# A change to a kernel

A Trainium2 kernel in raw Bass. Each change is traced through the code before it is run; then its result is given, and at the end why.

## The inputs

From the reference program:

~~~python
kernel_name = 'mk_decoder_preln_d1_seqx_r8_d85b9a'
~~~

The reference program's inputs, by name, type and shape:

~~~text
x: float32 [16, 56, 128]
ctx_1024: float32 [16, 1500, 128]
fside_BxS2_0: float32 [16, 1500]
L0_attn_qkv_w: float32 [384, 128]
L0_attn_qkv_b: float32 [384]
L0_attn_proj_w: float32 [128, 128]
L0_attn_proj_b: float32 [128]
L0_xattn_Wq: float32 [128, 128]
L0_xattn_Wk: float32 [128, 128]
L0_xattn_Wv: float32 [128, 128]
L0_xattn_Wo: float32 [128, 128]
L0_ffn_Wg: float32 [128, 32]
L0_ffn_W1: float32 [32, 128, 64]
L0_ffn_W2: float32 [32, 64, 128]
L0_ffn_W3: float32 [32, 128, 64]
L0_ffn_Ws1: float32 [128, 128]
L0_ffn_Ws2: float32 [128, 128]
L0_ffn_Ws3: float32 [128, 128]
~~~

## The kernel

This version passes the check below. Parts that the changes do not touch are left out, as marked.

~~~python
from contextlib import ExitStack
import numpy as np
import concourse.bass as bass
from concourse import mybir
from concourse.alu_op_type import AluOpType as ALU
F32 = mybir.dt.float32
F16 = mybir.dt.float16
U32 = mybir.dt.uint32
ACT = mybir.ActivationFunctionType
AX = mybir.AxisListType
B, S, D, H = 16, 56, 128, 16
HD = D // H
NKEY, KT = 1500, 12
KP = NKEY // KT
T = B * S
TT = T // 128
# ... lines 17 to 25 left out
CAP = 4 * T * TOPK // NE
# ... lines 27 to 30 left out
EPS = 1e-5
HALF = T // 2
NFIRST, NREST = 4, 4 * (G - 1)
PARTS = [((0, 4), (4, B)), ((0, 4), (4, B // 2), (B // 2, B))]
# ... lines 35 to 51 stand in the diff
    if not isinstance(r, int) and c < 1:
        return misc_index(r, c + 3, use) - 3 * len(MISC)
    i = 3 * r + c if isinstance(r, int) else c
    n = BEFORE_LOOP + sum(used(0, j, u) for j in range(-2, i) for u in MISC)
    n += [u for u in MISC if used(0, i, u)].index(use)
    return n if isinstance(r, int) else n + 3 * len(MISC) * r
def batch_index(r, c, use):
    return misc_index(r, c - 2, use)
def early(r, c):
    return isinstance(r, int) and 3 * r + c < EARLY
def self_uses(j):
    return [u for u, lag in (("tr", 3), ("sel", 2)) if 0 <= j - lag < B] + ["out"] * (j == OUT_STEP)
def self_index(r, c, use):
    j = 2 * r + c if isinstance(r, int) else c
    n = sum(len(self_uses(k)) for k in range(j)) + self_uses(j).index(use)
# ... lines 67 to 71 left out
def build(nc, x_d, ctx_d, bias_d, qkv_w, qkv_b, proj_w, proj_b, wq, wk, wv, wo,
          wg, w1, w2, w3, ws1, ws2, ws3, out_d):
    with ExitStack() as stack:
        sb = lambda n, s, d: stack.enter_context(nc.sbuf_tensor(n, s, d))
        sem = lambda n: stack.enter_context(nc.semaphore(n))
        ident = sb("ident", [128, 128], F32)
        identh = sb("identh", [128, 128], F16)
# ... lines 79 to 82 left out
        zero = sb("zero", [128, 1, 1], F32)
        ones_h = sb("ones_h", [128, 128], F16)
        before = sb("before", [128, 128], F16)
        pairsel = sb("pairsel", [64, NP, 2, HE], F16)
# ... lines 87 to 89 left out
        wt1 = sb("wt1", [128, 8, 128], F16)
        wt2 = sb("wt2", [128, 8, 128], F16)
        wk3 = sb("wk3", [128, 2, G, 3, 32], F16)
# ... lines 93 to 95 left out
        bv = sb("bv", [S, D], F32)
        bp = sb("bp", [128, D], F32)
        xs = sb("xs", [128, TT, D], F32)
        xn = sb("xn", [128, TT, D], F32)
# ... lines 100 to 103 left out
        xt1 = sb("xt1", [128, T], F16)
        xt2 = sb("xt2", [128, T], F16)
        q1 = sb("q1", [128, T], F16)
        q2 = sb("q2", [128, T], F16)
        attn = sb("attn", [128, T], F32)
        qs = sb("qs", [SELF_ROWS, B, H, S], F16)
        late = sb("late", [128, 2, T], F32)
        qd = [late[:].rearrange("p a t -> p (a t)").bitcast(F16).rearrange("p (b h q) -> p b h q", b=B, h=HG),
              sb("qd2", [128, B, HG, S], F16)[:]]
        xt32, yt = late[:, 0], late[:, 1]
        qsb = [sb(f"qsb{n}", [128, H, S], F16) for n in range(3)]
# ... lines 115 to 122 stand in the diff
        bh = sb("bh", [KP, B, KT], F16)
        bh32 = sb("bh32", [KP, B, KT], F32)
        bres = sb("bres", [KP, B, KT], F32)
        brow = sb("brow", [KT, B, KP], F16)
# ... lines 127 to 129 left out
        mrow = sb("mrow", [8, 112], F16)
        mself = sb("mself", [112, B, 8], F32)
        mrow_self = sb("mrow_self", [128, 112], F16)
        osb = sb("osb", [128, 224], F32)
        rec = sb("rec", [S, 4, 4], F32)
        tok = sb("tok", [128, D], F32)
        flat = lambda t, d, n, o=0: t[:].rearrange("p a b -> p (a b)").bitcast(d)[:, o:o + n]
        wf = [flat(ks[1], F32, 384, 384 * n).rearrange("p (a b) -> p a b", a=3) for n in range(NW)]
        wh = [flat(ks[2], F16, 768, 2048 + 768 * n).rearrange("p (h a b) -> p h a b", h=2, a=3) for n in range(NW)]
        u1_sb = [flat(v[1], F16, HALF, 2 * HALF * 2 + HALF * n) for n in range(2)]
        u2_sb = [flat(v[2], F16, HALF, 2 * HALF * 2 + HALF * n) for n in range(2)]
# ... lines 141 to 143 left out
        logit = flat(ctx[1], F32, 224).rearrange("p (j e) -> p j e", e=NE)
        prob = flat(ctx[1], F32, 224, 224).rearrange("p (j e) -> p j e", e=NE)
        chosen = flat(ctx[1], F32, 224, 448).rearrange("p (j e) -> p j e", e=NE)
        gate = flat(ctx[1], F32, 224, 672).rearrange("p (j e) -> p j e", e=NE)
        eq = flat(ctx[2], F32, 896).rearrange("p (j k e) -> p j k e", j=TT, k=TOPK)
        top8 = flat(ctx[2], F32, 56, 896).rearrange("p (j k) -> p j k", k=8)
        idx8 = flat(ctx[2], U32, 56, 960).rearrange("p (j k) -> p j k", k=8)
        idxf = flat(ctx[2], F32, 56, 1024).rearrange("p (j k) -> p j k", k=8)
        rmax = flat(ctx[2], F32, TT, 1088)
        rsum = flat(ctx[2], F32, TT, 1096)
        rrec = flat(ctx[2], F32, TT, 1104)
        chosen_h = flat(ks[2], F16, 224).rearrange("p (j e) -> p j e", e=NE)
        gpair = flat(ks[2], F16, 448, 256).rearrange("p (j e) -> p j e", e=64)
        gt = flat(ks[2], F16, T, 1024)[0:64]
# ... lines 158 to 199 left out
        mself_row = sem("mself_row")
        st_done = sem("st_done")
        exp_done = sem("exp_done")
# ... lines 203 to 209 stand in the diff
        o_psum = sem("o_psum")
        xb_ok = sem("xb_ok")
        x_ok = sem("x_ok")
        bias_step = sem("bias_step")
        bt_psum = sem("bt_psum")
        brow_ok = sem("brow_ok")
# ... lines 216 to 221 stand in the diff
        mrow_in = [sem(f"mrow_in{n}") for n in range(3)]
        mx_psum = sem("mx_psum")
        mx_read = sem("mx_read")
# ... lines 225 to 251 left out
        X = ((0, 512), (512, T))
# ... lines 253 to 258 left out
        def use_filled(r, c, use):
            if early(r, c):
                return prep_psum, len(PREP) * (3 * r + c) + PREP.index(use) + 1
            return misc_done, batch_index(r, c, use) + 1
        def use_read(r, c, use):
# ... lines 264 to 269 stand in the diff
            return ps[:, ((6, 0, 1) if 3 * r + c == 2 else (6, 4, 5))[j], :]
        block = stack.enter_context(nc.Block())
        @block.sync
        def _(sp):
# ... lines 274 to 282 left out
            sp.dma_start(bv[:], row(qkv_b[256:384]).to_broadcast([S, D])).then_inc(b_loaded, 16)
            sp.dma_start(bp[:], row(proj_b).to_broadcast([128, D])).then_inc(b_loaded, 16)
            sp.dma_start(wg_sb[:], wg).then_inc(b_loaded, 16)
            sp.dma_start(bcol[:], bias_d.rearrange("b (p t) -> p b t", t=KT)).then_inc(bias_loaded, 16)
            def load_ctx(r, c):
                if not live(r, c):
                    return
                if not isinstance(r, int) or 3 * r + c >= 3:
                    sp.wait_ge(ch_ok, 3 * r + c - 2)
                else:
                    sp.wait_ge(ctx_clear, 1)
                sp.dma_start(ctx[c % 3][0:KP], ctx_d[3 * r + c].rearrange("(p t) d -> p t d", t=KT)
# ... lines 295 to 300 stand in the diff
                    a = 1
                sp.wait_ge(qd_ok[k], 5 * n + 5 if k < 2 else 5)
                for g in range(G):
                    for row0, part in ((0, 0), (32, 0), (64, 1)):
                        sp.dma_start(qs[row0:row0 + 32, a:z, HG * g:HG * g + HG, :],
                                     qd[part][32 * g:32 * g + 32, a:z]).then_inc(qs_ok[k], 16)
            def key_stacks(r, c):
                n, b = c % 3, 3 * r + c
                for g in range(G):
                    sp.dma_start(ks[n][96:97, g, :].rearrange("o (t k) -> o t k", t=KT),
                                 brow[:, bass.ds(b, 1), :]).then_inc((rest_ok if g else first_ok)[n], 16)
                sp.wait_ge(*use_read(r, c, "K2"))
                for g in range(G):
                    for row0, part in ((0, 0), (32, 1), (64, 0)):
                        sp.dma_start(ks[n][row0:row0 + 32, g, :], k12[32 * g:32 * g + 32, part, :]
                                     ).then_inc((rest_ok if g else first_ok)[n], 16)
            def load_queries(r, c):
# ... lines 318 to 320 left out
                else:
                    sp.wait_ge(qs_ok[1], 2 * 12 * 16)
                    sp.wait_ge(qs_ok[2], 12 * 16)
# ... lines 324 to 338 stand in the diff
                for row0, part in ((0, 0), (32, 0), (64, 1)):
                    sp.dma_start(qsb[0][row0:row0 + 32, HG * g:HG * g + HG, :],
                                 qd[part][32 * g:32 * g + 32, 0]).then_inc(q0_ok[g], 16)
            query_stacks(1, 0)
            load_queries(0, 1)
            sp.wait_ge(st_done, B)
# ... lines 345 to 355 stand in the diff
                    sp.dma_start(qsb[(c + 1) % 3][97:98].rearrange("o (k h) q -> o k (h q)", k=8), mrow[:]
                                 ).then_inc(mrow_in[(c + 1) % 3], 16)
            iteration(0, -1)
# ... lines 359 to 365 stand in the diff
                iteration(4, c)
            def load_experts(n, a, b_, c_):
                for k, w in enumerate((a, b_, c_)):
# ... lines 369 to 371 left out
            sp.wait_ge(st_done, B + KT * (B - 2))
# ... lines 373 to 382 left out
            with sp.Fori(1, NP // NW, 1) as r:
# ... lines 384 to 393 left out
        def _(pool):
# ... lines 395 to 401 left out
            memset(zero[:], 0.0)
# ... lines 403 to 406 left out
            nc.gpsimd.tensor_copy(identh[:], ident[:]).then_inc(ident_ok, 1)
# ... lines 408 to 412 left out
            for n in range(3):
                last = memset(ctx[n][96:128], 0.0)
# ... lines 415 to 420 left out
                                        ).then_inc(rstd_ok, 1)
            def split_ctx(r, c):
                if not live(r, c):
# ... lines 424 to 438 stand in the diff
            step(memset(ks[2][96:ROWS].rearrange("p g k -> p (g k)").bitcast(F32), TWO_BIGS))
            split_ctx(0, 0)
            pool.wait_ge(ch_ok, 1)
# ... lines 442 to 473 left out
            with pool.Fori(1, 4, 1) as r:
# ... lines 475 to 478 left out
            def split_experts(u, n, it):
# ... lines 480 to 482 left out
                nc.gpsimd.tensor_tensor(wh[n][:, 0], wf[n][:], zero[:].to_broadcast([128, 3, 128]), ALU.add
                                        ).then_inc(wh_step, 1)
                pool.wait_ge(wh_step, u + 1)
                nc.gpsimd.tensor_tensor(wh[n][:, 1], wf[n][:], wh[n][:, 0], ALU.subtract
                                        ).then_inc(wh_ok, 1)
            rstd_of(2, 0)
            pool.wait_ge(st_done, B + KT * (B - 1))
# ... lines 490 to 492 left out
            with pool.Fori(1, NP // NW, 1) as r:
# ... lines 494 to 497 left out
        def _(pe):
            mm, tr = nc.tensor.matmul, nc.tensor.transpose
            pe.wait_ge(ident_ok, 1)
            pe.wait_ge(w_loaded, 6 * 16)
            for half in range(2):
                for n in range(4):
                    last = tr(ps[:, half, 128 * n:128 * n + 128], wnat[:, 4 * half + n], ident[:])
                last.then_inc(wt_psum, 1)
            def transpose_norm(n, half, bank, done):
                a, z = X[half]
                pe.wait_ge(xn_ok, TT * n + z // 128)
                for j in range(a // 128, z // 128):
                    last = tr(ps[:, bank, 128 * j - a:128 * j - a + 128], xn[:, j], ident[:])
                last.then_inc(done, 1)
            def project(weight, half, bank, done):
                cols = slice(HALF * half, HALF * half + HALF)
                split_matmul(ps[:, bank, 0:HALF], wt1[:, weight], wt2[:, weight],
                             xt1[:, cols], xt2[:, cols]).then_inc(done, 1)
            def out_project(n, half, out, done):
                a, z = X[half]
                for j in range(a // 128, z // 128):
# ... lines 519 to 542 stand in the diff
            def value_project(r, c, j):
                if early(r, c):
                    pe.wait_ge(*use_read(r, c, f"K{j}"))
                else:
# ... lines 547 to 556 stand in the diff
            pe.wait_ge(xt2_ok, 2)
            for half in range(2):
                project(SELF_W, half, 4 + half, q_psum)
            pe.wait_ge(b_loaded, 5 * 16)
# ... lines 561 to 574 left out
            def self_maxima(r):
                for k in range(4):
# ... lines 577 to 579 left out
                    for pair in range(8):
                        last = mm(ps[0:112, k, S * pair:S * pair + S],
                                  qs[0:96, bass.ds(b, 1), 2 * pair:2 * pair + 2, :].rearrange("p o h q -> p (o h q)"),
                                  kself[0:96, pair // 2, bass.ds(S * b, S)], start=True, stop=True)
# ... lines 584 to 590 stand in the diff
            for b in range(B):
# ... lines 592 to 610 stand in the diff
            pe.wait_ge(prep_read["V"], 6)
            def times_v(vt, pt, keys, first, last_):
                for quad in range(4):
                    mm(obank[32 * quad:32 * quad + 27, 0:168], vt[0:keys, 27 * quad:27 * quad + 27],
# ... lines 615 to 620 left out
            def pick_heads():
# ... lines 622 to 624 left out
                last.then_inc(misc_done, 1)
            def self_step(r, c):
                j, k = 2 * r + c, c % 2
                if self_live(r, c):
# ... lines 629 to 639 left out
                    mm(mbank[k][0:S, 0:D], xt1[:, tokens], wt1[:, SELF_W + 2], start=True, stop=False)
                    mm(mbank[k][0:S, 0:D], xt1[:, tokens], wt2[:, SELF_W + 2], start=False, stop=False)
                    mm(mbank[k][0:S, 0:D], xt2[:, tokens], wt1[:, SELF_W + 2], start=False, stop=True
                       ).then_inc(vself_psum, 1)
                if self_live(r, c - 3):
                    pe.wait_ge(misc_read, self_index(r, c, "tr"))
                    tr(misc[:, 0:128], tok[:], ident[:]).then_inc(misc_done, 1)
                if self_live(r, c - 1):
# ... lines 648 to 651 left out
                    times_v(v[2][:, 1 - k], p[1 - k], KP, True, True)
                if self_live(r, c - 2):
                    pe.wait_ge(misc_read, self_index(r, c, "sel"))
                    pe.wait_ge(o_read, j - 1)
                    pick_heads()
                if isinstance(r, int) and j == OUT_STEP:
                    pe.wait_ge(misc_read, self_index(r, c, "out"))
                    out_project(0, 0, misc, misc_done)
# ... lines 660 to 669 left out
            with pe.Fori(0, 5, 1) as r:
# ... lines 671 to 674 left out
            def router_logits(half, bank):
                a, z = TILES[half]
                pe.wait_ge(xt1_ok, 5 + half)
                for j in range(a, z):
                    last = mm(bank[:, NE * (j - a):NE * (j - a) + NE], xt32[:, 128 * j:128 * j + 128], wg_sb[:],
                              start=True, stop=True)
                return last
# ... lines 682 to 688 stand in the diff
                b, n = 3 * r + c + off, (c + off) % 3
                pair, part = k // 3, k % 3
                if isinstance(r, int) and b == 0 and k % 6 == 0:
                    pe.wait_ge(q0_ok[k // 6], 48)
                elif k == 0:
# ... lines 694 to 700 left out
                mm(mbank[k % 2][0:112, 0:CH], qsb[n][0:ROWS - 1, 2 * pair:2 * pair + 2].rearrange("p h q -> p (h q)"),
                   ks[n][0:ROWS - 1, pair // 2, CH * part:CH * part + CH], start=True, stop=True).then_inc(mx_psum, 1)
            def pv_tile(r, c, t):
                tile = B + KT * (3 * r + c) + t
                pe.wait_ge(exp_done, tile + 1)
                if t == 0:
# ... lines 707 to 720 stand in the diff
                        if tail(r, c, use) == "out":
                            out_project(1, 0, misc, misc_done)
                        if tail(r, c, use) == "norm":
                            transpose_norm(2, 0, 6, misc_done)
                        if tail(r, c, use) == "logits":
                            router_logits(0, misc).then_inc(misc_done, 1)
                        if use == "sel":
                            pe.wait_ge(o_read, B + 3 * r + c)
                            pick_heads()
                        elif use == "tr":
                            tr(misc[:, 0:128], tok[:], ident[:]).then_inc(misc_done, 1)
                        elif use == "mt":
                            pe.wait_ge(mcol_ok, 3 * r + c + 2)
                            tr(misc[0:8, 0:112], mcol[:], ident[0:112, 0:112]).then_inc(misc_done, 1)
                    if live(r, c):
                        if s == 0:
                            pe.wait_ge(mrow_in[c % 3], 16 * (r + c // 3 + 1))
                        pe.wait_ge(exp_done, B + KT * (3 * r + c) + s - 1)
                        for g in range(G):
                            last = mm(sbank[s % 2][0:KP, g // 2, 224 * (g % 2):224 * (g % 2) + 224],
                                      ks[c % 3][0:ROWS, g, KP * s:KP * s + KP],
# ... lines 742 to 745 left out
                    if live(r, c + off0):
                        max_chunk(r, c, off0, k0)
                    if s == 0 and live(r, c - 1):
                        pv_tile(r, c - 1, KT - 1)
                    if s > 0 and live(r, c):
                        pv_tile(r, c, s - 1)
                    if live(r, c + off1):
# ... lines 753 to 759 stand in the diff
            pe.wait_ge(prep_read["V"], 9)
            iteration(0, -1)
            pe.wait_ge(q2_ok, 4)
            iteration(0, 0)
            with pe.Fori(0, 4, 1) as r:
# ... lines 765 to 768 left out
            pe.wait_ge(misc_read, misc_index(4, 4, "tr") + 1)
# ... lines 770 to 772 left out
            def hidden(u, n, half, part):
                cols = slice(HALF * half, HALF * half + HALF)
                if part == 0 and not (isinstance(u, int) and u == 0):
                    pe.wait_ge(u_ok, 2 * u + half - 1)
                if part == 0 and half == 0:
                    pe.wait_ge(wh_ok, u + 1)
                return split_matmul(hb[half][part], wh[n][:, 0, part], wh[n][:, 1, part], xt1[:, cols], xt2[:, cols])
# ... lines 780 to 813 left out
            for j in range(TT):
                last = tr(ps[0:64, 5, :].bitcast(F16)[:, 128 * j:128 * j + 128], gpair[:, j], identh[:])
# ... lines 816 to 827 left out
            with pe.Fori(1, NP // NW, 1) as r:
# ... lines 829 to 833 left out
            for half, (a, z) in enumerate(OUT_TILES):
                pe.wait_ge(yt_ok, half + 1)
                for j in range(a, z):
                    last = tr(ps[:, half, 128 * (j - a):128 * (j - a) + 128], yt[:, 128 * j:128 * j + 128], ident[:])
                last.then_inc(yt_psum, 1)
        @block.scalar
        def _(act):
            A = nc.scalar.activation
            for half in range(2):
                act.wait_ge(wt_psum, half + 1)
                src = ps[:, half, :].rearrange("p (n e) -> p n e", n=4)
                if half == 0:
                    A(wk3[:, 0], src[:, SELF_W + 1].rearrange("p (g a c) -> p g a c", g=G, a=1).to_broadcast([128, G, 3, 32]),
# ... lines 847 to 849 left out
            def norm_out(n, half, bank, done, count):
                a, z = X[half]
                act.wait_ge(done, count)
                if n == 2:
                    A(xt32[:, a:z], ps[:, bank, 0:z - a], ACT.Copy)
                A(xt1[:, a:z], ps[:, bank, 0:z - a], ACT.Copy).then_inc(xt1_ok, 1)
# ... lines 856 to 882 left out
            def take_keys(r, c, j):
                act.wait_ge(*use_filled(r, c, f"K{j}"))
# ... lines 885 to 888 left out
                A(k12[:, 0, CH * j:CH * j + CH], use_bank(r, c, j)[:, 0:CH], ACT.Copy).then_inc(k1_ok, 1)
            def take_values(r, c, j):
                act.wait_ge(*use_filled(r, c, f"V{j}"))
                A(v[c % 3][0:KP, 4 * j:4 * j + 4, :].rearrange("p t (h e) -> p t h e", h=H)[:, :, :, 0:HD],
# ... lines 893 to 899 stand in the diff
                last = A(brow[:, 4 * k:4 * k + 4, :],
# ... lines 901 to 911 stand in the diff
                if self_live(r, c):
                    act.wait_ge(st_done, j + 1)
                    if not (isinstance(r, int) and j < 2):
# ... lines 915 to 917 left out
                if self_live(r, c - 3):
                    act.wait_ge(misc_done, self_index(r, c, "tr") + 1)
                    A(attn[:, bass.ds(S * (j - 3), S)], misc[:, 0:S], ACT.Copy).then_inc(misc_read, 1)
                if self_live(r, c - 1):
                    act.wait_ge(pv_done, j)
                    if self_live(r, c - 2):
                        act.wait_ge(misc_done, self_index(r, c, "sel") + 1)
# ... lines 925 to 935 left out
                self_step(0, c)
            with act.Fori(0, 5, 1) as r:
                for c in (3, 4):
# ... lines 939 to 949 stand in the diff
                i = 3 * r + c
                for s in range(KT):
                    use = MISC[s]
                    if used(r, c, use):
                        if tail(r, c, use) == "norm":
                            norm_out(2, 0, 6, misc_done, misc_index(r, c, use) + 1)
                        elif use[0] in "KV":
                            take[use[0]](r, c + 2, int(use[1]))
                        elif use == "tr":
                            act.wait_ge(misc_done, misc_index(r, c, use) + 1)
                            A(attn[:, bass.ds(S * (i - 1), S)], misc[:, 0:S], ACT.Copy).then_inc(misc_read, 1)
                        elif use == "mt":
                            act.wait_ge(misc_done, misc_index(r, c, use) + 1)
                            A(mrow[:], misc[0:8, 0:112], ACT.Copy, scale=1.0 / BIG).then_inc(misc_read, 1)
                    if live(r, c):
                        tile = B + KT * i + s
                        act.wait_ge(st_done, tile + 1)
                        act.wait_ge(pv_done, tile - 1)
                        A(p[s % 2][0:KP].rearrange("p (a c) -> p a c", a=2), sbank[s % 2][0:KP, :, 0:448],
                          ACT.Exp, scale=SCALE,
                          bias=bres[:, bass.ds(i, 1), s:s + 1].rearrange("p o t -> p (o t)")).then_inc(exp_done, 1)
                    if s == 0 and live(r, c - 1):
# ... lines 972 to 978 stand in the diff
            iteration(0, -1)
            second_queries(1, 2)
            iteration(0, 0)
            with act.Fori(0, 4, 1) as r:
# ... lines 983 to 1008 left out
            with act.Fori(2, NP + 1, 1) as u:
# ... lines 1010 to 1018 left out
        def _(dve):
# ... lines 1020 to 1032 left out
            def norm_apply(n, half):
                dve.wait_ge(rstd_ok, 2 * n + half + 1)
                for j in range(*TILES[half]):
                    V.tensor_scalar(xn[:, j], xs[:, j], mv[:, j, 0:1], rstd[:, j:j + 1],
                                    ALU.subtract, ALU.mult).then_inc(xn_ok, 1)
            def norm_out(n, half, bank, done):
                a, z = X[half]
                dve.wait_ge(xt1_ok, 2 * n + half + 1)
                V.tensor_tensor(xt2[:, a:z], ps[:, bank, 0:z - a], xt1[:, a:z], ALU.subtract).then_inc(done, 1)
            def first_queries(n, k):
# ... lines 1043 to 1048 left out
                V.tensor_tensor(qd[0][:, a:z],
                                q1[:].rearrange("p (b o q) -> p b o q", b=B, o=1)[:, a:z].to_broadcast(shape),
                                headmask[:].rearrange("p (a h b) -> p a h b", a=1, b=1).to_broadcast(shape),
                                ALU.mult).then_inc(qd_ok[k], 1)
            def add_to_x(tiles, bank, done):
                a, z = tiles
                V.tensor_tensor(xs[:, a:z], xs[:, a:z],
                                bank[:, 0:128 * (z - a)].rearrange("p (j d) -> p j d", d=D), ALU.add
# ... lines 1057 to 1060 left out
            for half in range(2):
                norm_apply(0, half)
            dve.wait_ge(grp_ok, 1)
            V.tensor_reduce(headmask[:], grp[:].rearrange("p g h -> p h g"), axis=AX.X, op=ALU.add).then_inc(mask_ok, 1)
            for half in range(2):
                dve.wait_ge(wt1_ok, half + 1)
                if half == 0:
                    V.tensor_tensor(wk3[:, 1], ps[:, 0, 128:256].rearrange("p (g a c) -> p g a c", g=G, a=1)
                                    .to_broadcast([128, G, 3, 32]), wk3[:, 0], ALU.subtract)
                V.tensor_tensor(wt2[:, 4 * half:4 * half + 4], ps[:, half, :].rearrange("p (n e) -> p n e", n=4),
                                wt1[:, 4 * half:4 * half + 4], ALU.subtract).then_inc(wt2_ok, 1)
# ... lines 1072 to 1078 left out
            V.scalar_tensor_tensor(bres[:].rearrange("p b t -> p (b t)"), bh32[:].rearrange("p b t -> p (b t)"),
                                   -BIG / SQ, bcol[:].rearrange("p b t -> p (b t)"), ALU.mult, ALU.add
                                   ).then_inc(bias_step, 1)
            dve.wait_ge(b_loaded, 5 * 16)
            for half in range(2):
                cols = slice(HALF * half, HALF * half + HALF)
                dve.wait_ge(q1_ok, half + 1)
                V.scalar_tensor_tensor(q2[:, cols], ps[:, 4 + half, 0:HALF], bq[:, 0:1], q1[:, cols],
                                       ALU.add, ALU.subtract).then_inc(q2_ok, 1)
            dve.wait_ge(mask_ok, 1)
            first_queries(0, 0)
            for u in range(2 * G):
                g, cols = u // 2, slice(HALF * (u % 2), HALF * (u % 2) + HALF)
                dve.wait_ge(ks1_ok, u + 1)
# ... lines 1093 to 1108 stand in the diff
                    dve.wait_ge(mself_psum, b + 1)
                    V.tensor_reduce(mself[:, bass.ds(b, 1), :].rearrange("p o k -> p (o k)"),
                                    ps[0:112, k, 0:8 * S].rearrange("p (k s) -> p k s", k=8),
                                    axis=AX.X, op=ALU.max, negate=True).then_inc(mself_ok, 1)
# ... lines 1113 to 1126 stand in the diff
            def normalize(batches):
                part = misc[0:S, 0:144].rearrange("p (k a e) -> p k a e", k=4, a=4)
                V.reciprocal(rec[:], part[:, :, :, HD]).then_inc(norm_step, 1)
                dve.wait_ge(norm_step, batches + 1)
                V.tensor_tensor(tok[0:S, 0:96].rearrange("p (a k e) -> p k a e", a=4, k=3), part[:, 0:3, :, 0:HD],
                                rec[:, 0:3, :].rearrange("p k (a o) -> p k a o", o=1).to_broadcast([S, 3, 4, HD]),
                                ALU.mult)
                V.tensor_tensor(tok[0:S, 96:128].rearrange("p (a e) -> p a e", a=4), part[:, 3, :, 0:HD],
                                rec[:, 3, :].rearrange("p (a o) -> p a o", o=1).to_broadcast([S, 4, HD]),
                                ALU.mult).then_inc(misc_read, 1)
            def self_step(r, c):
                j, k = 2 * r + c, c % 2
                if self_live(r, c):
# ... lines 1140 to 1142 left out
                    V.tensor_tensor(v[2][0:S, k].rearrange("p (h e) -> p h e", h=H)[:, :, 0:HD],
                                    mbank[k][0:S, 0:D].rearrange("p (h e) -> p h e", h=H),
                                    bv[:].rearrange("p (h e) -> p h e", h=H), ALU.add).then_inc(vself_ok, 1)
                if self_live(r, c - 2):
                    dve.wait_ge(misc_done, self_index(r, c, "sel") + 1)
                    normalize(j - 2)
                if isinstance(r, int) and j == OUT_STEP:
                    dve.wait_ge(xb_ok, 1)
                    dve.wait_ge(misc_done, self_index(r, c, "out") + 1)
                    add_to_x(TILES[0], misc, misc_read)
                    dve.wait_ge(misc_read, self_index(r, c, "out") + 1)
                    norm_stats(1, 0)
                if isinstance(r, int) and j == OUT_STEP + 1:
                    norm_apply(1, 0)
                if isinstance(r, int) and j == OUT_STEP + 3:
                    norm_out(1, 0, 4, xt2_ok)
                if isinstance(r, int) and j == OUT_STEP + 4:
                    dve.wait_ge(q1_ok, 3)
                    V.tensor_tensor(q2[:, 0:HALF], ps[:, 5, 0:HALF], q1[:, 0:HALF], ALU.subtract).then_inc(q2_ok, 1)
# ... lines 1162 to 1168 left out
            with dve.Fori(0, 5, 1) as r:
                for c in (3, 4):
                    self_step(r, c)
            for c in range(3, 9):
                self_step(5, c)
            dve.wait_ge(o_psum, 1)
# ... lines 1175 to 1184 stand in the diff
                steps[0] += 1
                ins.then_inc(rt_step, 1)
                dve.wait_ge(rt_step, steps[0])
            def shifted_logits(half, bank, done, count):
                j = slice(*TILES[half])
                n = j.stop - j.start
                lg = bank[:, 0:n * NE].rearrange("p (j e) -> p j e", e=NE)
                step(V.tensor_reduce(rmax[:, j], lg, axis=AX.X, op=ALU.max))
                V.tensor_tensor(logit[:, j], lg, rmax[:, j].rearrange("p (j o) -> p j o", o=1).to_broadcast([128, n, NE]),
                                ALU.subtract).then_inc(done, 1)
                dve.wait_ge(done, count)
            def route(half, part):
                j = slice(*TILES[half])
                n = j.stop - j.start
                if part == 1:
                    dve.wait_ge(rt_exp, half + 1)
                    step(V.tensor_reduce(rsum[:, j], prob[:, j], axis=AX.X, op=ALU.add))
                    step(V.reciprocal(rrec[:, j], rsum[:, j]))
                    step(V.tensor_tensor(prob[:, j], prob[:, j],
                                         rrec[:, j].rearrange("p (j o) -> p j o", o=1).to_broadcast([128, n, NE]), ALU.mult))
                if part == 2:
# ... lines 1206 to 1212 left out
                if part == 3:
                    step(V.tensor_tensor(eq[:, j],
                                         idxf[:, j, 0:TOPK].rearrange("p j (k o) -> p j k o", o=1).to_broadcast([128, n, TOPK, NE]),
                                         expert_no[:].rearrange("p (a b e) -> p a b e", a=1, b=1).to_broadcast([128, n, TOPK, NE]),
                                         ALU.is_equal))
                if part == 4:
                    step(V.tensor_reduce(chosen[:, j], eq[:, j].rearrange("p j k e -> p j e k"), axis=AX.X, op=ALU.add))
                    V.tensor_copy(chosen_h[:, j], chosen[:, j])
                    step(V.tensor_tensor(gate[:, j], prob[:, j], chosen[:, j], ALU.mult))
            def iteration(r, c):
                i = 3 * r + c
                for s in range(KT):
                    use = MISC[s]
                    if used(r, c, use):
                        if tail(r, c, use) == "out":
                            dve.wait_ge(misc_done, misc_index(r, c, use) + 1)
                            add_to_x(TILES[0], misc, misc_read)
                            dve.wait_ge(misc_read, misc_index(r, c, use) + 1)
                            norm_stats(2, 0)
                        elif tail(r, c, use) == "norm":
                            norm_out(2, 0, 6, misc_read)
                        elif tail(r, c, use) == "logits":
# ... lines 1235 to 1241 stand in the diff
                            normalize(B + i - 1)
                    if isinstance(r, int) and i == -1 and s == 9:
                        dve.wait_ge(q1_ok, 4)
                        V.tensor_tensor(q2[:, HALF:T], ps[:, 3, 0:HALF], q1[:, HALF:T], ALU.subtract).then_inc(q2_ok, 1)
                    if isinstance(r, int) and i == B - 2 and s == 3:
                        norm_apply(2, 0)
                    if isinstance(r, int) and i == B - 1 and s in (4, 5, 7, 8):
                        route(0, (4, 5, 7, 8).index(s) + 1)
                    for off, k in chunks(s):
                        if not live(r, c + off):
# ... lines 1252 to 1266 left out
            with dve.Fori(0, 4, 1) as r:
# ... lines 1268 to 1275 left out
            norm_apply(2, 1)
# ... lines 1277 to 1281 left out
            def second_part(u, half):
                dve.wait_ge(u1_ok, 2 * u + half + 1)
                V.tensor_tensor(u2_sb[half], u_sb[half], u1_sb[half], ALU.subtract).then_inc(u2_ok, 1)
# ... lines 1285 to 1299 left out
            step(V.tensor_tensor(gpair[:, :, NE:64], gate, gpair[:, :, 0:NE], ALU.subtract))
            dve.wait_ge(gt_psum, 1)
            V.tensor_copy(gt, ps[0:64, 5, :].bitcast(F16)[:, 0:T]).then_inc(gt_ok, 1)
# ... lines 1303 to 1313 left out
            with dve.Fori(1, NP, 1) as u:
# ... lines 1315 to 1324 left out
def kernel(**inputs):
# ... lines 1326 to 1335 left out
    out = nc.dram_tensor("out", (B, S, D), _mybir.dt.float32, kind="ExternalOutput").ap()
    (x, ctx, bias, qkv_w, qkv_b, proj_w, proj_b, wq, wk, wv, wo, wg, w1, w2, w3, ws1, ws2, ws3) = args
    build(nc, x, ctx, bias, qkv_w, qkv_b, proj_w, proj_b, wq, wk, wv, wo, wg, w1, w2, w3, ws1, ws2, ws3, out)
    r = _run(nc, [arrays], core_ids=[0])
    return r.results[0]["out"]
~~~

## The check

Each version is built for the chip and then run in the instruction-level simulator with its race detector on. The run must end, and the outputs must be finite and agree with the reference within bounds. A version can fail by a data race, a semaphore race, a deadlock, NaN or inf, wrong values, a read of memory that it has not written, or a refusal by the build. The simulator fills memory that was never written with NaN and refuses most reads of bytes that still belong to an earlier tile. The race detector takes semaphore waits and drains, with what follows from them, as order. Queue order serves between TensorE's matmuls and transposes, except in the row-tile case below; on another engine it does not order a compute instruction's write after an earlier compute instruction's read, whatever the distance. It also counts as data races, when nothing orders them, two engines on one PSUM bank and 32-partition quadrant, reads included; two matmuls from different row tiles of one tiling mode into one bank and quadrant; and two Pool instructions in which different Q7 cores both read or both write the same 16 partitions, the cores being counted from each operand's start partition. A wait on an engine's compute instruction covers its earlier compute instructions. Most reads of SBUF or PSUM bytes last written under another tensor's name are refused, padding included.

## Change 1, to the kernel above

~~~diff
--- before.py
+++ after.py
@@ -35,17 +35,19 @@
 SELF_ROWS = 97
 EARLY = 3
 OUT_STEP = 13
-PREP = ["T0", "T1", "T2", "K0", "K1", "K2", "V0", "V1", "V2"]
-MISC = ["T0", "K0", "T1", "K1", "T2", "K2", "sel", "V0", "V1", "V2", "mt", "tr"]
-TAIL = {(B - 2, "T0"): "out", (B - 2, "K2"): "norm", (B - 1, "T0"): "logits"}
-OFFSET = {"T": 2, "K": 2, "V": 2, "s": -1, "t": -1, "m": 1}
+PREP = ["K0", "K1", "K2", "V0", "V1", "V2"]
+MISC = ["", "K0", "", "K1", "", "K2", "sel", "V0", "V1", "V2", "mt", "tr"]
+TAIL = {(B - 2, "K0"): "out", (B - 2, "K2"): "norm", (B - 1, "K0"): "logits"}
+OFFSET = {"K": 2, "V": 2, "s": -1, "t": -1, "m": 1}
 BEFORE_LOOP = 2 * B + 1
 def live(r, c):
     return not isinstance(r, int) or 0 <= 3 * r + c < B
 def prep_live(r, c):
     return not isinstance(r, int) or EARLY <= 3 * r + c < B
 def used(r, c, use):
-    return (prep_live if use[0] in "TKV" else live)(r, c + OFFSET[use[0]]) or tail(r, c, use) is not None
+    if not use:
+        return False
+    return (prep_live if use[0] in "KV" else live)(r, c + OFFSET[use[0]]) or tail(r, c, use) is not None
 def tail(r, c, use):
     return TAIL.get((3 * r + c, use)) if isinstance(r, int) else None
 def misc_index(r, c, use):
@@ -115,8 +117,8 @@
         ks = [sb(f"ks{n}", [128, G, NKEY], F16) for n in range(3)]
         kself = ks[2][:, :, 0:T]
         ctx = [sb(f"ctx{n}", [128, KT, D], F32) for n in range(3)]
-        ch = [sb(f"ch{n}", [128, 2, KT, D], F16) for n in range(3)]
-        ct = sb("ct", [128, 2, KT, 128], F16)
+        ch = sb("ch", [128, 2, KT, D], F16)
+        ct = [sb(f"ct{n}", [128, 2, KT, 128], F16) for n in range(3)]
         k12 = sb("k12", [128, 2, NKEY], F16)
         v = [sb(f"v{n}", [128, KT, VW], F32) for n in range(3)]
         bcol = sb("bcol", [KP, B, KT], F32)
@@ -203,7 +205,7 @@
         pv_done = sem("pv_done")
         o_read = sem("o_read")
         prep_psum = sem("prep_psum")
-        prep_read = {u: sem(f"prep_read{u}") for u in "TKV"}
+        prep_read = {u: sem(f"prep_read{u}") for u in "KV"}
         misc_done = sem("misc_done")
         misc_read = sem("misc_read")
         norm_step = sem("norm_step")
@@ -216,6 +218,7 @@
         ctx_loaded = [sem(f"ctx_loaded{n}") for n in range(3)]
         ch_step = sem("ch_step")
         ch_ok = sem("ch_ok")
+        ct_ok = [sem(f"ct_ok{n}") for n in range(3)]
         k1_ok = sem("k1_ok")
         first_ok = [sem(f"first_ok{n}") for n in range(3)]
         rest_ok = [sem(f"rest_ok{n}") for n in range(3)]
@@ -264,6 +267,8 @@
             if early(r, c):
                 return prep_read[use[0]], 3 * (3 * r + c) + int(use[1]) + 1
             return misc_read, batch_index(r, c, use) + 1
+        def ct_landed(r, c):
+            return ct_ok[c % 3], 16 * (r + c // 3 + 1)
         def use_bank(r, c, j):
             if not early(r, c):
                 return misc
@@ -295,6 +300,19 @@
                              ).then_inc(ctx_loaded[c % 3], 16)
             for c in range(3):
                 load_ctx(0, c)
+            def transpose_ctx(r, c):
+                if not live(r, c):
+                    return
+                n, b = c % 3, 3 * r + c
+                sp.wait_ge(ch_ok, b + 1)
+                if not isinstance(r, int) or b > 0:
+                    sp.wait_ge(*ct_landed(r, c - 1))
+                if isinstance(r, int) and 3 <= b < 3 + EARLY:
+                    sp.wait_ge(*use_filled(r, c - 3, "V2"))
+                elif not isinstance(r, int) or b >= 3:
+                    sp.wait_ge(misc_done, misc_index(r, c - 3, "K0"))
+                sp.dma_start_transpose(out=ct[n][:].rearrange("p a t k -> p (a t) k"),
+                                       in_=ch[:].rearrange("p a t d -> p (a t d)")).then_inc(ct_ok[n], 16)
             def query_stacks(n, k):
                 a, z = PARTS[n][k]
                 if n and k == 0:
@@ -324,15 +342,18 @@
                 sp.dma_start(qsb[n][0:96], qs[0:96, bass.ds(b, 1)].rearrange("p o h q -> p (o h) q")
                              ).then_inc(qsb_ok[n], 16)
             query_stacks(0, 0)
+            transpose_ctx(0, 0)
             query_stacks(0, 1)
             sp.wait_ge(brow_ok, 1)
             sp.wait_ge(big_ok, 1)
             key_stacks(0, 0)
             load_ctx(0, 3)
+            transpose_ctx(0, 1)
             sp.wait_ge(mselfr_ok, 1)
             sp.dma_start(qs[96:97].rearrange("o b (k h) q -> o (b k) (h q)", k=8), mrow_self[:]
                          ).then_inc(mself_row, 16)
             key_stacks(0, 1)
+            transpose_ctx(0, 2)
             sp.wait_ge(st_done, B // 2)
             sp.wait_ge(qd_ok[0], 10)
             for g in range(G):
@@ -345,11 +366,14 @@
             key_stacks(0, 2)
             load_queries(0, 2)
             def iteration(r, c):
-                if not isinstance(r, int) or 3 * r + c >= 1:
-                    load_ctx(r, c + 3)
+                if not isinstance(r, int) or 3 * r + c >= 0:
+                    load_ctx(r, c + 4)
                 if prep_live(r, c + 2):
                     sp.wait_ge(st_done, B + KT * (3 * r + c))
                     load_queries(r, c + 2)
+                if not isinstance(r, int) or 3 * r + c >= 0:
+                    transpose_ctx(r, c + 3)
+                if prep_live(r, c + 2):
                     key_stacks(r, c + 2)
                 if live(r, c + 1):
                     sp.wait_ge(misc_read, misc_index(r, c, "mt") + 1)
@@ -359,7 +383,7 @@
             query_stacks(1, 1)
             query_stacks(1, 2)
             iteration(0, 0)
-            with sp.Fori(0, 4, 1) as r:
+            for r in range(4):
                 for c in (1, 2, 3):
                     iteration(r, c)
             for c in (1, 2, 3, 4):
@@ -424,15 +448,12 @@
                     return
                 n, b = c % 3, 3 * r + c
                 pool.wait_ge(ctx_loaded[n], 16 * (r + c // 3 + 1))
-                if not isinstance(r, int) or b >= 3:
-                    if isinstance(r, int):
-                        pool.wait_ge(*use_filled(r, c - 3, "T2"))
-                    else:
-                        pool.wait_ge(misc_done, misc_index(r, c - 4, "T0"))
-                nc.gpsimd.tensor_tensor(ch[n][:, 0], ctx[n][:], zero[:].to_broadcast([128, KT, D]), ALU.add
+                if not isinstance(r, int) or b > 0:
+                    pool.wait_ge(*ct_landed(r, c - 1))
+                nc.gpsimd.tensor_tensor(ch[:, 0], ctx[n][:], zero[:].to_broadcast([128, KT, D]), ALU.add
                                         ).then_inc(ch_step, 1)
                 pool.wait_ge(ch_step, b + 1)
-                nc.gpsimd.tensor_tensor(ch[n][:, 1], ctx[n][:], ch[n][:, 0], ALU.subtract).then_inc(ch_ok, 1)
+                nc.gpsimd.tensor_tensor(ch[:, 1], ctx[n][:], ch[:, 0], ALU.subtract).then_inc(ch_ok, 1)
             rstd_of(0, 0)
             rstd_of(0, 1)
             pool.wait_ge(rstd_ok, 2)
@@ -519,24 +540,14 @@
                     last = mm(out[:, 128 * j - a:128 * j - a + 128], attn[:, 128 * j:128 * j + 128],
                               wt32[:, n], start=True, stop=True)
                 last.then_inc(done, 1)
-            def ctx_transpose(r, c, j):
+            def key_project(r, c, j):
                 if not early(r, c):
-                    pe.wait_ge(misc_read, batch_index(r, c, f"T{j}"))
+                    pe.wait_ge(misc_read, batch_index(r, c, f"K{j}"))
                 elif 3 * r + c:
                     pe.wait_ge(*use_read(r, c - 1, f"V{j}"))
-                pe.wait_ge(ch_ok, 3 * r + c + 1)
-                bank = use_bank(r, c, j).bitcast(F16)
-                for part in range(2):
-                    for t in range(4):
-                        o = 512 * part + 128 * t
-                        last = tr(bank[:, o:o + 128], ch[c % 3][:, part, 4 * j + t], identh[:])
-                last.then_inc(use_filled(r, c, "T0")[0], 1)
-            def key_project(r, c, j):
-                if early(r, c):
-                    pe.wait_ge(*use_read(r, c, f"T{j}"))
-                else:
-                    pe.wait_ge(misc_read, batch_index(r, c, f"K{j}"))
-                c1, c2 = ct[:, 0, 4 * j:4 * j + 4, 0:KP], ct[:, 1, 4 * j:4 * j + 4, 0:KP]
+                if j == 0:
+                    pe.wait_ge(*ct_landed(r, c))
+                c1, c2 = ct[c % 3][:, 0, 4 * j:4 * j + 4, 0:KP], ct[c % 3][:, 1, 4 * j:4 * j + 4, 0:KP]
                 out = use_bank(r, c, j)[:, 0:CH].rearrange("p (t k) -> p t k", t=4)
                 split_matmul(out, wt1[:, CROSS_W + 1], wt2[:, CROSS_W + 1], c1, c2
                              ).then_inc(use_filled(r, c, "K0")[0], 1)
@@ -547,10 +558,10 @@
                     pe.wait_ge(misc_read, batch_index(r, c, f"V{j}"))
                 for t in range(4):
                     last = split_matmul(use_bank(r, c, j)[0:KP, 128 * t:128 * t + 128],
-                                        ct[:, 0, 4 * j + t, 0:KP], ct[:, 1, 4 * j + t, 0:KP],
+                                        ct[c % 3][:, 0, 4 * j + t, 0:KP], ct[c % 3][:, 1, 4 * j + t, 0:KP],
                                         wt1[:, CROSS_W + 2], wt2[:, CROSS_W + 2])
                 last.then_inc(use_filled(r, c, "V0")[0], 1)
-            prepare = {"T": ctx_transpose, "K": key_project, "V": value_project}
+            prepare = {"K": key_project, "V": value_project}
             for half in range(2):
                 transpose_norm(0, half, 2 + half, xt_psum)
             pe.wait_ge(wt2_ok, 2)
@@ -584,7 +595,7 @@
                     last.then_inc(mself_psum, 1)
             pe.wait_ge(q2_ok, 2)
             pe.wait_ge(ks2_ok, 6)
-            for use in PREP[0:6]:
+            for use in PREP[0:3]:
                 prepare[use[0]](0, 0, int(use[1]))
             pe.wait_ge(bias_step, 2)
             pe.wait_ge(ks2_ok, 8)
@@ -592,19 +603,17 @@
                 last = tr(ps[0:KT, (2, 3, 0, 7)[b // 4], 128 * (b % 4):128 * (b % 4) + KP],
                           bh32[:, b], ident[0:KP, 0:KP])
             last.then_inc(bt_psum, 1)
-            for use in PREP[6:]:
+            for use in PREP[3:]:
                 prepare[use[0]](0, 0, int(use[1]))
             pe.wait_ge(brow_ok, 1)
             pe.wait_ge(qs_ok[0], 12 * 16)
             self_maxima(0)
-            for use in PREP[0:3]:
-                prepare[use[0]](0, 1, int(use[1]))
             pe.wait_ge(qs_ok[1], 12 * 16)
             with pe.Fori(1, B // 4, 1) as r:
                 self_maxima(r)
             pe.wait_ge(mself_ok, B)
             tr(ps[:, 0, 0:112], mself[:].rearrange("p b k -> p (b k)"), ident[0:112, 0:112]).then_inc(mselft_psum, 1)
-            for use in PREP[3:]:
+            for use in PREP:
                 prepare[use[0]](0, 1, int(use[1]))
             pe.wait_ge(mselfr_ok, 1)
             pe.wait_ge(mself_row, 16)
@@ -682,7 +691,7 @@
             pe.wait_ge(misc_read, BEFORE_LOOP)
             out_project(0, 1, ps[:, 0], o_psum)
             pe.wait_ge(x_ok, 1)
-            for use in PREP[0:6]:
+            for use in PREP[0:3]:
                 prepare[use[0]](0, 2, int(use[1]))
             pe.wait_ge(q2_ok, 3)
             def max_chunk(r, c, off, k):
@@ -707,14 +716,14 @@
                     if isinstance(r, int):
                         pe.wait_ge(*use_read(r, c, "V2"))
                     else:
-                        pe.wait_ge(misc_read, misc_index(r, c, "T0"))
+                        pe.wait_ge(misc_read, misc_index(r, c, "K0"))
                     pe.wait_ge(o_read, B + 3 * r + c)
                 times_v(v[c % 3][:, t], p[t % 2], KP, t == 0, t == KT - 1)
             def iteration(r, c):
                 for s in range(KT):
                     use = MISC[s]
                     if used(r, c, use):
-                        if use[0] in "TKV" and not tail(r, c, use):
+                        if use[0] in "KV" and not tail(r, c, use):
                             prepare[use[0]](r, c + 2, int(use[1]))
                         else:
                             pe.wait_ge(misc_read, misc_index(r, c, use))
@@ -753,7 +762,7 @@
                         max_chunk(r, c, off1, k1)
             iteration(0, -2)
             transpose_norm(1, 1, 2, xt_psum)
-            for use in PREP[6:]:
+            for use in PREP[3:]:
                 prepare[use[0]](0, 2, int(use[1]))
             pe.wait_ge(xt2_ok, 4)
             project(CROSS_W, 1, 3, q_psum)
@@ -893,7 +902,7 @@
                   use_bank(r, c, j)[0:KP, :].rearrange("p (t h e) -> p t h e", t=4, h=H), ACT.Copy
                   ).then_inc(use_read(r, c, "V0")[0], 1)
             take = {"K": take_keys, "V": take_values}
-            for use in PREP[3:6]:
+            for use in PREP[0:3]:
                 take[use[0]](0, 0, int(use[1]))
             act.wait_ge(bt_psum, 1)
             for k, bank in enumerate((2, 3, 0, 7)):
@@ -901,11 +910,11 @@
                          ps[0:KT, bank, :].rearrange("p (b k) -> p b k", b=4)[:, :, 0:KP], ACT.Copy)
             last.then_inc(brow_ok, 1)
             act.wait_ge(ones_ok, 1)
-            for use in PREP[6:]:
+            for use in PREP[3:]:
                 take[use[0]](0, 0, int(use[1]))
             act.wait_ge(mselft_psum, 1)
             A(mrow_self[:], ps[:, 0, 0:112], ACT.Copy, scale=1.0 / BIG).then_inc(mselfr_ok, 1)
-            for use in PREP[3:]:
+            for use in PREP:
                 take[use[0]](0, 1, int(use[1]))
             def self_step(r, c):
                 j, k = 2 * r + c, c % 2
@@ -939,11 +948,11 @@
                     self_step(r, c)
             for c in range(3, 9):
                 self_step(5, c)
-            for use in PREP[3:6]:
+            for use in PREP[0:3]:
                 take[use[0]](0, 2, int(use[1]))
             norm_out(1, 1, 2, xt_psum, 4)
             act.wait_ge(pv_done, B)
-            for use in PREP[6:]:
+            for use in PREP[3:]:
                 take[use[0]](0, 2, int(use[1]))
             act.wait_ge(bias_step, 3)
             def iteration(r, c):
@@ -972,7 +981,7 @@
                         act.wait_ge(pv_done, B + KT * i)
                         A(osb[:], obank[:, 0:224], ACT.Copy).then_inc(o_read, 1)
                     if s == 3 and isinstance(r, int) and i == B - 1:
-                        act.wait_ge(misc_read, misc_index(r, c, "T0") + 1)
+                        act.wait_ge(misc_read, misc_index(r, c, "K0") + 1)
                         A(prob[:, 0:4], logit[:, 0:4], ACT.Exp).then_inc(rt_exp, 1)
             act.wait_ge(q_psum, 4)
             A(q1[:, HALF:T], ps[:, 3, 0:HALF], ACT.Copy).then_inc(q1_ok, 1)
@@ -1093,16 +1102,11 @@
                 V.scalar_tensor_tensor(kself[32:64, g, cols], ps[32:64, (1, 6, 7, 0)[u % 4], 0:HALF], bk[32:64, g:g + 1],
                                        kself[32:64, g, cols], ALU.add, ALU.subtract).then_inc(ks2_ok, 1)
             first_queries(0, 1)
-            def take_ctx(r, c, j):
-                dve.wait_ge(*use_filled(r, c, f"T{j}"))
-                V.tensor_copy(ct[:, :, 4 * j:4 * j + 4, :],
-                              use_bank(r, c, j).bitcast(F16).rearrange("p (a t k) -> p a t k", a=2, t=4)
-                              ).then_inc(use_read(r, c, "T0")[0], 1)
             def take_keys(r, c, j):
                 dve.wait_ge(k1_ok, 3 * (3 * r + c) + j + 1)
                 V.tensor_tensor(k12[:, 1, CH * j:CH * j + CH], use_bank(r, c, j)[:, 0:CH],
                                 k12[:, 0, CH * j:CH * j + CH], ALU.subtract).then_inc(use_read(r, c, "K0")[0], 1)
-            take = {"T": take_ctx, "K": take_keys}
+            take = {"K": take_keys}
             def self_maxima(r):
                 for k in range(4):
                     b = 4 * r + k
@@ -1113,14 +1117,12 @@
             for n in range(2):
                 V.memset(p[n][:], 0.0)
             V.memset(tok[:], 0.0).then_inc(clear_ok, 1)
-            for use in PREP[0:6]:
+            for use in PREP[0:3]:
                 take[use[0]](0, 0, int(use[1]))
             self_maxima(0)
-            for use in PREP[0:3]:
-                take[use[0]](0, 1, int(use[1]))
             with dve.Fori(1, B // 4, 1) as r:
                 self_maxima(r)
-            for use in PREP[3:6]:
+            for use in PREP[0:3]:
                 take[use[0]](0, 1, int(use[1]))
             V.tensor_tensor(xs[:], xs[:], bp[:].rearrange("p (o d) -> p o d", o=1).to_broadcast([128, TT, D]),
                             ALU.add).then_inc(xb_ok, 1)
@@ -1175,10 +1177,8 @@
             add_to_x(TILES[1], ps[:, 0], x_ok)
             dve.wait_ge(x_ok, 1)
             norm_stats(1, 1)
+            norm_apply(1, 1)
             for use in PREP[0:3]:
-                take[use[0]](0, 2, int(use[1]))
-            norm_apply(1, 1)
-            for use in PREP[3:6]:
                 take[use[0]](0, 2, int(use[1]))
             steps = [0]
             def step(ins):
@@ -1235,7 +1235,7 @@
                             dve.wait_ge(st_done, B + KT * i)
                             dve.wait_ge(misc_done, misc_index(r, c, use) + 1)
                             shifted_logits(0, misc, misc_read, misc_index(r, c, use) + 1)
-                        elif use[0] in "TK":
+                        elif use[0] == "K":
                             take[use[0]](r, c + 2, int(use[1]))
                         elif use == "sel":
                             dve.wait_ge(misc_done, misc_index(r, c, use) + 1)
~~~

### Trace

1. The hunks, in order.
   - `PREP` loses the T uses (9 to 6). `MISC` keeps 12 slots, three of them `""`. `TAIL` moves "out" and "logits" from "T0" to "K0". `used` returns False for `""`.
   - `ch` becomes one buffer and `ct` becomes three.
   - `prep_read` loses "T", the three `ct_ok` semaphores appear, and `ct_landed` is added.
   - SP gains `transpose_ctx` (crossbar DMA from `ch` to `ct[n]`). `load_ctx` moves one batch ahead. The SP loop over r is unrolled.
   - Pool `split_ctx` waits on `ct_landed`.
   - PE loses `ctx_transpose`; `key_project` waits on `ct_landed`. PREP slices, pv_tile and the iteration test are renamed.
   - ACT: PREP slices, and a T0 wait that becomes K0.
   - DVE loses `take_ctx`; `norm_apply(1, 1)` moves earlier.

2. Space. One `ch` is 2·12·128·2 = 6144 bytes per partition. Before, three `ch` and one `ct` took 24576; after, one `ch` and three `ct` take 24576. This closes at zero growth.

3. Is the new DMA legal? It is fp16, SBUF to SBUF, 128 partitions, issued from SP. `ch` is viewed as [128, 3072] and `ct[n]` as [128, 24, 128], so each 128-column block lands as the transposed block `tr` used to give. The Trainium skill's page "DMA: Bandwidth & Descriptors" asks for HWDGE, a 2-byte dtype, an SBUF destination and a partition dim that is a multiple of 16; all hold. In the printed lines every transpose comes from SP, so there is one transposing stream. Rows 125 to 127 of `ch` come from `memset(ctx[n][96:128], 0.0)` through 128-partition splits, so they are written.

4. Does `ch` survive until its transpose ends? Pool waits `*ct_landed(r, c - 1)` before writing `ch[:, 0]`: for batch 1 that is `ct_ok[0] >= 16`, for batch 4 `ct_ok[0] >= 32`. SP waits `ch_ok >= b + 1` before reading. Each `ct_ok[n]` has at most one transfer in flight, because SP waits for batch b-1 before issuing b. Closed by those waits.

5. Is `ct[n]` overwritten while PE reads it? For b = 3 to 5 SP waits for V2 of batch b-3. For b = 6 it waits `misc_done >= misc_index(r, c - 3, "K0")`, the count of all fills before iteration 3. V2 of batch 3 is in iteration 1, so it is covered. With SP unrolled, r is an int and the number is exact.

6. Early banks: batch 0 now opens on K0 in bank 6 after `pe.wait_ge(ks2_ok, 6)`, which covers u = 5, the bank 6 reader; banks 4 and 5 are covered by `q2_ok` 2. Batch 1 waits for V_j of batch 0 and batch 2 for V_j of batch 1. For batch 2 in banks 0 and 1, `pe.wait_ge(x_ok, 1)` precedes and covers DVE's read of bank 0. The self-step lines that use the other banks are partly left out. No fault is visible here.

7. Does the shared `misc` count still match? `misc_index` lies below the first hunk and is unchanged: `return n if isinstance(r, int) else n + 3 * len(MISC) * r`. PE, ACT and DVE still run symbolic loops, for example `with pe.Fori(0, 4, 1) as r:`. The increments each iteration are those uses for which `used` is True.
   - Before the change all 12 steady uses were live, so a trip of three iterations advanced the count by 36 = 3·12.
   - After it, the three `""` slots give False. Nine uses remain: K0, K1, K2, sel, V0, V1, V2, mt, tr. A trip advances the count by 27.
   - `len(MISC)` is still 12, so the symbolic target advances by 36.

8. Numbers for the first trip. `BEFORE_LOOP` = 33. Iteration -2 uses nothing. Iteration -1 uses only mt, and iteration 0 uses only mt (batch 2 is early, and sel and tr would be batch -1). So at i = 1 the static part is n = 35, and K0 is first in its list. In trip r = 0, c = 1, PE's `pe.wait_ge(misc_read, batch_index(r, c, f"K{j}"))`, called with c + 2 = 3, gives `misc_index(r, 1, "K0")` = 35. That matches 35 prior reads. Iterations 1, 2 and 3 then start at 35, 44 and 53 and end at 62, and the computed n for c = 2 and c = 3 follows these values through the `sum`. The first trip closes.

9. Second trip, r = 1, c = 1 (the loop body lines are left out; SP's matching loop runs c = 1, 2, 3, as does the index arithmetic). At s = 1, K0 requires `misc_read >= 35 + 36 = 71`. Fills so far are 62, so at most 62 reads can have happened.
   - Could anything else raise `misc_read`? The printed increments in these loops, `take_keys`, `take_values`, the tr and mt copies and `normalize`, each follow a wait on `misc_done` (for the DVE half of K, on `k1_ok`, itself behind it). `misc_done` is raised by PE alone, and PE is stopped.
   - ACT's target for the same K0 is `misc_done >= 72` against 62 produced, so it is stuck as well.
   - SP's int targets are right, but they cannot advance PE.
   The cycle is closed: PE waits for reads of fills it has not issued.

10. Could the symbolic branch `misc_index(r, c + 3, use) - 3 * len(MISC)` (c < 1) hide an earlier race in trip 0, since it comes out 9 low? On PE, `pv_tile(r, c - 1, KT - 1)` reaches c = 0 only at t = 11, and that wait sits under `t == 0`. `key_stacks` and `transpose_ctx` are now int on SP, and `split_ctx` no longer uses the index. No printed line in the loops meets it.

11. The tail. With "out" and "logits" on K0, ACT tests only `tail(...) == "norm"` and then `elif use[0] in "KV"`. At i = 14 and i = 15 ACT would therefore enter `take_keys` for batches 16 and 17 and, at i = 14, read `misc` beside DVE's `add_to_x`, with no order between the two engines on that PSUM bank. Under "T0" that branch was skipped. This is a second fault, a bank conflict, but it lies in iteration 14, after the r = 1 trip.

12. Ranking. The stall of step 9 depends on no timing: 71 is demanded and 62 is the most that can exist, in iteration 4. The conflict of step 11 would need iteration 14 and is not reached. Left-out lines (Pool's order around `big_ok`, the unseen self-step lines) could hide something earlier, but the printed lines show none. The forecast is that the run stops with PE, ACT and the engines behind them waiting for ever.

Verdict before the run: it deadlocks (chance of passing: 3 in 100).

### Result

The version deadlocked.

~~~text
DeadlockException: Deadlock detected!
simulate(): machine quiescent with 6 timeline(s) still parked — deadlock:
  Core 0: ACT waits for PE, PE waits for ACT.
  The program has branches, so an instruction said to be still to come may never run.
  Core 0: ACT is stuck at I-6700 (FusedRegOps, just before kernel.py:898): misc_done (Sem154) is 62 and must be >= 72. PE I-2253 (Matmult, kernel.py:261) adds 1 on each pass of its loop, and PE is stuck in that loop at I-6678; 45 more instructions would add to it.
  Core 0: PE is stuck at I-6678 (FusedRegOps, just before kernel.py:259): misc_read (Sem155) is 62 and must be >= 71. ACT I-4842 (Activation, kernel.py:901) adds 1 on each pass of its loop, and ACT is stuck in that loop at I-6700; 45 more instructions would add to it.
  Core 0: PL is stuck at I-796 (EventSemaphore, just before kernel.py:453): ctx_loaded0 (Sem163) is 48 and must be >= 64. SP I-346 (DMACopy, kernel.py:299) would add 16, but comes 13 instructions after I-331, where SP is stuck; 2 more instructions would add to it.
  Core 0: DVE is stuck at I-5943 (TensorTensor, kernel.py:1107): k1_ok (Sem171) is 18 and must be >= 19. ACT I-4764 (Activation, kernel.py:898) adds 1 on each pass of its loop, and ACT is stuck in that loop at I-6700; 13 more instructions would add to it.
  Core 0: SP is stuck at I-331 (DMACopy, kernel.py:333): misc_read (Sem155) is 62 and must be >= 65. ACT I-4842 (Activation, kernel.py:901) adds 1 on each pass of its loop, and ACT is stuck in that loop at I-6700; 45 more instructions would add to it.
~~~

## Trying a fix

Steps 7 to 9 found this: PE's `misc_read` 62 against 71 and ACT's `misc_done` 62 against 72. Both strides in `misc_index` must count only named slots, nine per iteration. Step 11's ACT branch needs a tail test, so it is mended too.

~~~diff
--- before.py
+++ after.py
@@ -53,9 +53,9 @@
 def misc_index(r, c, use):
     if not isinstance(r, int) and c < 1:
-        return misc_index(r, c + 3, use) - 3 * len(MISC)
+        return misc_index(r, c + 3, use) - 3 * sum(map(bool, MISC))
     i = 3 * r + c if isinstance(r, int) else c
     n = BEFORE_LOOP + sum(used(0, j, u) for j in range(-2, i) for u in MISC)
     n += [u for u in MISC if used(0, i, u)].index(use)
-    return n if isinstance(r, int) else n + 3 * len(MISC) * r
+    return n if isinstance(r, int) else n + 3 * sum(map(bool, MISC)) * r
 def batch_index(r, c, use):
     return misc_index(r, c - 2, use)
@@ -963,5 +963,5 @@
                         if tail(r, c, use) == "norm":
                             norm_out(2, 0, 6, misc_done, misc_index(r, c, use) + 1)
-                        elif use[0] in "KV":
+                        elif use[0] in "KV" and not tail(r, c, use):
                             take[use[0]](r, c + 2, int(use[1]))
                         elif use == "tr":
~~~

The second trip now asks PE for 62 reads and ACT for 63 fills, and each trip advances 27 in both the symbolic and the integer form. The new test keeps ACT off `misc` in iterations 14 and 15, leaving DVE as the only reader there. No space changes. The remaining risk is code first reached after iteration 4: the moved tail uses, left-out lines that rest on the old slots, and the values of the transposed blocks, which the deadlock kept unchecked. Chance of passing: 85 in 100.

The patched version passed the check.

The run confirms that both strides and the tail test together let the program end with values in bounds; the patched version was not run on a chip. The stride edit in the last line of `misc_index` removes the stall that the message shows; no printed line of the symbolic loops reaches the stride of the `c < 1` branch. The edits add no wait and give up nothing of the change. No run tested the tail test alone, so the conflict it removes rests on the printed lines, and part of ACT's `take_keys` is left out. That test also does less than was said before the run: it keeps ACT off `misc` only at the two moved "K0" uses. ACT still copies from `misc` for "tr" in iterations 14 and 15 and for "norm" and "mt" in iteration 14. The run bears out the transposed values that the deadlock had left unchecked.

## Why change 1 failed

The rule is in the code: a symbolic semaphore target that is to name the same use in every loop trip must advance per trip by the increments made in that trip. Before the change all 12 slots were used in steady state, so `len(MISC)` was also the true count. The second rule is for the tail: two engines may not use one PSUM bank and quadrant without order, and under "T0" ACT's K branch was never entered there. A chip would hang too, since the waits of the second trip can never be met.

The trace in hindsight. Steps 7 to 9 decided it, and their figures are those of the message. Step 9 took the values of c in the left-out loop bodies from SP's printed loop, and the result agrees.

Step 11 named a second fault. The failing run stopped before iteration 14, so that fault never showed in a run. The patched version removes it with `and not tail(r, c, use)`.

The patched version passed with the `ch` and `ct` hand-over of steps 4 and 5 and the bank order of step 6 untouched by the repair, which settles those doubts for the simulator.

To carry over. When entries of a schedule list are blanked rather than removed, check each symbolic semaphore target that strides by the list's length against the increments one loop trip really makes, starting with the second trip. When a special case moves to another key, check every engine's branch on that key.
